# A change to a kernel

A Trainium2 kernel in raw Bass. Each change is traced through the code before it is run; then its result is given, and at the end why.

## The inputs

The reference program's inputs, by name, type and shape:

~~~text
x: float32 [16, 128, 128]
ctx_2048: float32 [16, 128, 256]
itok_Bx1_68_817: int32 [16, 1]
mask_BxS2_if0: int32 [16, 128]
mask_BxS2_fk1: float32 [16, 128]
g_xattn: float32 [4]
g_ffn: float32 [4]
L0_xattn_b: float32 [128]
L0_ffn_Wg: float32 [8, 128]
L0_ffn_bg: float32 [8]
L0_ffn_W1: float32 [8, 512, 128]
L0_ffn_b1: float32 [8, 512]
L0_ffn_W3: float32 [8, 512, 128]
L0_ffn_b3: float32 [8, 512]
L0_ffn_W2: float32 [8, 128, 512]
L0_ffn_b2: float32 [8, 128]
L1_xattn_W_in: float32 [128, 128]
L1_xattn_b_in: float32 [128]
L1_xattn_g_res: float32 [128]
L1_xattn_g_init: float32 [256]
L1_ffn_w1_w: float32 [512, 128]
L1_ffn_w1_s: float32 [512]
L1_ffn_w2_w: float32 [512, 128]
L1_ffn_w2_s: float32 [512]
L1_ffn_h1_w: float32 [512, 512]
L1_ffn_h1_s: float32 [512]
L1_ffn_h2_w: float32 [512, 512]
L1_ffn_h2_s: float32 [512]
L1_ffn_w3_w: float32 [128, 512]
L1_ffn_w3_s: float32 [128]
L2_xattn_W_src: float32 [256, 256]
L2_xattn_b_src: float32 [256]
L2_xattn_W_tgt: float32 [128, 128]
L2_xattn_b_tgt: float32 [128]
L2_xattn_W_out: float32 [128, 256]
L2_xattn_b_out: float32 [128]
L2_ffn_Wg: float32 [128, 8]
L2_ffn_bg: float32 [8]
L2_ffn_W1: float32 [8, 128, 512]
L2_ffn_b1: float32 [8, 512]
L2_ffn_W2: float32 [8, 512, 128]
L2_ffn_b2: float32 [8, 128]
L2_ffn_gamma: float32 [128]
L2_ffn_beta: float32 [128]
L3_xattn_w_qkv: float32 [384, 128]
L3_xattn_w_proj: float32 [128, 128]
L3_xattn_b_proj: float32 [128]
L3_ffn_router_w: float32 [128, 8]
L3_ffn_router_b: float32 [8]
L3_ffn_we_gate: float32 [8, 128, 128]
L3_ffn_we_up: float32 [8, 128, 128]
L3_ffn_we_down: float32 [8, 128, 128]
~~~

## The kernel

This version passes the check below. Parts that the changes do not touch are left out, as marked.

~~~python
from contextlib import ExitStack
import numpy as np
import concourse.bass as bass
from concourse import mybir
F32 = mybir.dt.float32
F32R = mybir.dt.float32r
I32 = mybir.dt.int32
U32 = mybir.dt.uint32
ALU = mybir.AluOpType
ACT = mybir.ActivationFunctionType
AX = mybir.AxisListType
NBAT = 16
# ... lines 13 to 19 left out
VC_COLS = [("b1", 32), ("b3", 32), ("b2", 8), ("w1s", 4), ("w2s", 4), ("h1s", 4), ("h2s", 4), ("w3s", 1),
# ... lines 21 to 25 left out
def places(cols):
    at, out = 0, {}
    for name, n in cols:
        out[name] = (at, at + n)
        at += n
    return out, at
WSP, WSN = places(WS_COLS)
VCP, VCN = places(VC_COLS)
BRP, BRN = places(BR_COLS)
CPP, CPN = places(CP_COLS)
# ... lines 36 to 39 left out
        self.sem = ctx.enter_context(nc.semaphore("s_" + name))
# ... lines 41 to 45 left out
        self.sem = ctx.enter_context(nc.semaphore("s_" + name))
        self.n = 0
    def up(self):
        self.n += 1
        return self.sem, 1
# ... lines 51 to 69 left out
class Kernel:
    def __init__(self, nc, ctx, A, out):
        self.nc, self.ctx, self.A, self.out = nc, ctx, A, out
        self.sig = Names(nc, ctx)
        self.dv, self.po, self.ac = (Chain(nc, ctx, n) for n in ("dve_chain", "pool_chain", "act_chain"))
        self.phase_end = self.sig("phase_end")
        self.phases = 0
        self.SA, self.SB = (ctx.enter_context(nc.psum_tensor(f"banks{i}", [128, 1024], F32)) for i in range(2))
        self.PS = [t[:, 512 * i:512 * i + 512] for t in (self.SA, self.SB) for i in range(2)] + \
                  [ctx.enter_context(nc.psum_tensor(f"bank{i}", [128, 512], F32)) for i in range(4, 8)]
        sb = self.sb
        self.X = sb(ctx, "X", [128, NBAT, 128])
# ... lines 82 to 99 left out
        self.GB = sb(ctx, "GB", [128, 2, 128])
# ... lines 101 to 103 left out
    def sb(self, stack, name, shape, dt=F32):
        return stack.enter_context(self.nc.sbuf_tensor(name, shape, dt))
# ... lines 106 to 120 left out
    def end_phase(self, counts):
# ... lines 122 to 127 left out
        for name, n in counts.items():
# ... lines 129 to 147 left out
        nc, A, sig = self.nc, self.A, self.sig
        sp, act, dve, pool, pe = nc.sync, nc.scalar, nc.vector, nc.gpsimd, nc.tensor
        dv = self.dv
        self.SQ = SQ = self.sb(self.ctx, "SQ", [128, 4, NBAT])
        LI = self.sb(self.ctx, "LI", [128, NBAT], I32)
        CTX, X, BR, VC = self.CTX, self.X, self.BR, self.VC
# ... lines 154 to 175 left out
        mul, add = (1.0 + LN_EPS, LN_EPS * LN_EPS) if rms else (over, over * LN_EPS)
# ... lines 177 to 195 left out
class Heads:
    def __init__(self, K, st, tag, HD, NB, NV, extra=0):
        self.K, self.HD, self.NB, self.NV = K, HD, NB, NV
# ... lines 199 to 202 left out
        self.P = self.NH * NB // 8
        self.WO = 32 * self.NH
        sb = K.sb
        self.QT = sb(st, f"QT{tag}", [128, 4, self.W])
        self.NM = sb(st, f"NM{tag}", [128, 4, self.NH])
        self.NMT = sb(st, f"NMT{tag}", [self.NH, 2, 128])
        self.EE = sb(st, f"EE{tag}", [128, 2, 2 * self.P, 512])
# ... lines 210 to 217 left out
    def init(self, eng, col):
        K = self.K
        eng.wait_ge(*K.sig("cp")(16))
        self.constant_rows(eng, self.QT[:, :, :].rearrange("p i w -> p (i w)"), 4 * self.NG, col).then_inc(K.sig("qc").sem, 1)
    def init_values(self):
        pool, K, HD, po = self.K.nc.gpsimd, self.K, self.HD, self.K.po
# ... lines 224 to 229 left out
        act, K, HD, n = self.K.nc.scalar, self.K, self.HD, self.NV * self.WO // 128
# ... lines 231 to 236 left out
    def counts(self):
        n, f = NBAT, NBAT * self.P
        return {"qc": 1, "sums_made": 1, "s1": f, "m1": f, "nm_turned": n, "nmt": n, "s2": f, "ee": f, "pv": n, "ot": n, "o_turned": n,
                "on": n, "part": self.parted} | {f"q{i}": 16 * 4 for i in range(4)} | {f"qm{i}": 16 * 4 for i in range(4)}
    parted = 0
    def fills(self, n):
        return self.P * n
    def places(self, p, i):
        if self.NB == 2:
            return [(2 * (p // 2) + i, 2 * (p % 2) + m // 2, m % 2) for m in range(4)]
        if self.NG == 2:
            return [(2 * (m // 2) + i, m % 2, 0) for m in range(4)]
        return [(2 * p + i, m, 0) for m in range(4)]
    def weights(self, b, h, kb):
        x, g = (h % 4 + 2) % 4, h // 4
        i = x % 2
        if self.NB == 2:
            p, m = 2 * (x // 2) + g // 2, 2 * (g % 2) + kb
# ... lines 255 to 258 left out
        return self.EE[:, b % 2, 2 * p + i, 128 * m:128 * m + 128]
    def sp_rows(self, row, src, sem):
        return self.K.nc.sync.dma_start(row.rearrange("p (g t) -> p g t", g=self.NG), src).then_inc(sem, 16)
    def sp_queries(self, b, src):
        return self.sp_rows(self.QT[0:128:self.step, b % 4, :], src, self.K.sig(f"q{b % 4}").sem)
    def sp_largest(self, b):
        sp, sig = self.K.nc.sync, self.K.sig
        sp.wait_ge(*sig("nmt")(b + 1))
        row = self.QT[31:128:32, b % 4, :]
        sp.dma_start(row.rearrange("u (g q) -> u g q", g=self.NG), self.NMT[:, b % 2, :]).then_inc(sig(f"qm{b % 4}").sem, 16)
    def queries_in(self, b):
        return self.K.sig(f"q{b % 4}")(16 * (b // 4 + 1))
    def largest_in(self, b):
        return self.K.sig(f"qm{b % 4}")(16 * (b // 4 + 1))
# ... lines 273 to 281 left out
    def pe_largest(self, b, T):
        pe, sig = self.K.nc.tensor, self.K.sig
        pe.wait_ge(*sig("m1")(self.fills(b + 1)))
        return pe.transpose(T[0:self.NH, :], self.NM[:, b % 4, :], self.K.ident)
    def pe_scores(self, p, b1, moving, b3, keys):
        pe, sig, K = self.K.nc.tensor, self.K.sig, self.K
        do1, do3 = 0 <= b1 < NBAT, 0 <= b3 < NBAT
        n1, n3 = self.fills(b1) + p, self.fills(b3) + p
        if do1:
            if p == 0:
                pe.wait_ge(*self.queries_in(b1))
                self.pe_keys_in(b1)
            if n1 >= 1:
                pe.wait_ge(*sig("m1")(n1))
        if do3:
            if p == 0:
                pe.wait_ge(*self.largest_in(b3))
            if n3 >= 1:
                pe.wait_ge(*sig("ee")(n3))
        wide = 128 * self.NB
        for m in range(4):
            if self.NG == 2 and m == 2 and (do1 or do3):
                ins.then_inc(sig("part").sem, 1)
                self.parted += 1
                pe.wait_ge(*sig("part")(self.parted))
            if do1 and m % self.NB == 0:
                for i in range(2):
                    u, g, _ = self.places(p, i)[m]
                    r = slice(32 * u, 32 * u + 31)
                    out = K.SA[:, 512 * i + 128 * m:512 * i + 128 * m + wide]
                    if self.NB == 2:
                        out = out.rearrange("p (a k) -> p a k", a=2)
                    ins = pe.matmul(out, self.QT[r, b1 % 4, 128 * g:128 * g + 128], moving(r, 128 * g), start=True, stop=True)
                if m + self.NB == 4:
                    ins.then_inc(sig("s1").sem, 1)
            if do3:
                for i in range(2):
                    u, g, kb = self.places(p, i)[m]
                    u = (u + 2) % 4
                    r = slice(32 * u, 32 * u + 32)
                    ins = pe.matmul(K.SB[:, 512 * i + 128 * m:512 * i + 128 * m + 128], keys(kb, r, 128 * g),
                                    self.QT[r, b3 % 4, 128 * g:128 * g + 128], start=True, stop=True)
                if m == 3:
                    ins.then_inc(sig("s2").sem, 1)
    def pe_values(self, b, slots, h0, h1):
        pe, sig, NB = self.K.nc.tensor, self.K.sig, self.NB
        pe.wait_ge(*sig("ee")(self.fills(b + 1)))
        for g in range(h0 // 4, h1 // 4):
            for kb in range(NB):
                for u in range(4):
                    h = 4 * g + u
                    ins = pe.matmul(self.K.PS[4][32 * u:32 * u + 32, 128 * g:128 * g + 128],
                                    self.VV[:, slots[kb], 32 * h:32 * h + 32], self.weights(b, h, kb), start=(kb == 0),
                                    stop=(kb == NB - 1))
        return ins
    def pe_out(self, b, T):
        pe, sig = self.K.nc.tensor, self.K.sig
        pe.wait_ge(*sig("ot")(b + 1))
        self.turn(T, self.OT[:, b % 2, 0:self.WO], self.NH // 4).then_inc(sig("o_turned").sem, 1)
    def act_largest(self, b, T):
        act, sig = self.K.nc.scalar, self.K.sig
        act.wait_ge(*sig("nm_turned")(b + 1))
        if b >= 2:
            act.wait_ge(*self.largest_in(b - 2))
        return act.copy(self.NMT[:, b % 2, :], T[0:self.NH, :])
    def act_exp(self, b, p):
        act, sig = self.K.nc.scalar, self.K.sig
        if p == 0 and b >= 2:
            act.wait_ge(*sig("pv")(b - 1))
        act.wait_ge(*sig("s2")(self.fills(b) + p + 1))
        act.activation(self.EE[:, b % 2, 2 * p:2 * p + 2, :].rearrange("p i k -> p (i k)"), self.K.SB[:, :],
                       ACT.Exp).then_inc(sig("ee").sem, 1)
    def act_gather(self, b):
        act, sig = self.K.nc.scalar, self.K.sig
        act.wait_ge(*sig("pv")(b + 1))
# ... lines 357 to 359 left out
    def dve_max(self, b, p):
        dve, sig, src = self.K.nc.vector, self.K.sig, self.K.SA[:, :]
        nm = self.NM[:, b % 4, :]
        if p == 0 and b >= 4:
            dve.wait_ge(*sig("nm_turned")(b - 3))
        if self.NB == 2:
            out = nm.rearrange("p (u g) -> p u g", u=4)[:, 2 * (p // 2):2 * (p // 2) + 2, 2 * (p % 2):2 * (p % 2) + 2]
            src = src.rearrange("p (i g k) -> p i g k", i=2, g=2)
        elif self.NG == 2:
            out = nm.rearrange("p (a i g) -> p i a g", a=2, i=2)
            src = src.rearrange("p (i a g k) -> p i a g k", i=2, a=2, g=2)
        else:
            out, src = nm[:, 8 * p:8 * p + 8], src.rearrange("p (m k) -> p m k", m=8)
        dve.wait_ge(*sig("s1")(self.fills(b) + p + 1))
        dve.tensor_reduce(out, src, AX.X, ALU.max, negate=True).then_inc(sig("m1").sem, 1)
    def dve_out(self, b, T):
        dve, sig, dv, NH, HD = self.K.nc.vector, self.K.sig, self.K.dv, self.NH, self.HD
# ... lines 377 to 384 left out
    def pe_keys_in(self, b):
        raise NotImplementedError
class Heads0(Heads):
    def pe_keys_in(self, b):
        pe, sig = self.K.nc.tensor, self.K.sig
        pe.wait_ge(*sig(f"keys_in{b // 4}")(16))
        if b == 0:
            pe.wait_ge(*sig("key_masks")(16 * 4))
        if b % 4 == 0 and b >= 4:
            pe.wait_ge(*sig("key_masks")(16 * (b + 4)))
class Heads2(Heads):
    def pe_keys_in(self, b):
        pe, sig = self.K.nc.tensor, self.K.sig
        pe.wait_ge(*sig(f"keys_in{b % 4}")(16 * (b // 4 + 1)))
        if b == 0:
            pe.wait_ge(*sig("key_masks")(16 * 4))
class Heads3(Heads):
    def pe_keys_in(self, b):
        pe, sig = self.K.nc.tensor, self.K.sig
# ... lines 404 to 409 stand in the diff
        self.K, self.early = K, early
        self.BMT = K.sb(st, "BMT0", [16, 2, 128])
        self.IT = K.sb(st, "IT0", [16, 1], I32)
        self.ITF = K.sb(st, "ITF0", [16, 1])
        self.B0 = K.sb(st, "B00", [16, 128])
        self.XN = K.sb(st, "XN0", [128, 2, 128])
        self.QC = K.sb(st, "QC0", [128, 2, 128])
        self.EQ, self.SC, self.MT = (K.sb(st, n, [128, 512]) for n in ("EQ", "SC", "MT"))
        self.CB = self.UU = self.EQ
        self.H = Heads0(K, st, "0", 8, 1, 4)
        self.KT = K.sb(st, "KT0", [128, 8, 512])
        self.keys_constant(K.nc.vector, 0)
    def keys_constant(self, eng, g):
        K = self.K
# ... lines 424 to 426 left out
    def counts(self):
        n = NBAT
        return self.H.counts() | {"stats": n, "xn1": n, "x_turned": n, "qcc": n, "vv": n, "x_done": n,
                                  "key_masks": 16 * 16} | {f"kx{i}": 1 for i in range(2)} | \
            {"bm": 1, "itok": 16, "b0": 16} | {f"{n}{i}": 16 for n in ("x", "ctx") for i in range(1, 4)} | \
            {f"dep{n}": 4 for n in ("", "_eq", "_count", "_cb", "_sc", "_mix", "_mt", "_uu", "_sum", "_ms", "_rs")} | {f"keys_in{i}": 16 for i in range(4)}
# ... lines 433 to 435 left out
    def sp_keys(self, g):
        K, sig, sp = self.K, self.K.sig, self.K.nc.sync
        if g < 2:
            sp.wait_ge(*sig(f"kx{g}")(1))
        else:
            sp.wait_ge(*sig("s2")(self.H.fills(4 * g - 4)))
        c = 4 * g % 8
        sp.dma_start(self.KT[0:128:4, c:c + 4, :], K.A["keys"][:, 4 * g:4 * g + 4, :]).then_inc(sig(f"keys_in{g}").sem, 16)
    def sp_masks(self, b0, b1):
        K, sig, sp = self.K, self.K.sig, self.K.nc.sync
        for u in range(4):
            row = 32 * u + 1
            sp.dma_start(self.KT[row:row + 1, b0 % 8:b0 % 8 + b1 - b0, :].rearrange("p b (g k) -> p b g k", g=4),
                         self.BMT[b0:b1, 1, :].unsqueeze(1).to_broadcast([b1 - b0, 4, 128])).then_inc(sig("key_masks").sem, 16)
    def sp(self):
        K, H, sig, sp = self.K, self.H, self.K.sig, self.K.nc.sync
# ... lines 452 to 456 left out
        X, CTX = K.X, K.CTX
        for s in range(0, self.LAST + 1):
# ... lines 459 to 466 left out
            if s < NBAT:
                sp.wait_ge(*sig("qcc")(s + 1))
                if s >= 4:
                    sp.wait_ge(*sig("s2")(H.fills(s - 3)))
# ... lines 471 to 487 left out
    def pe(self):
        K, H, sig, pe = self.K, self.H, self.K.sig, self.K.nc.tensor
        A, B, C = (K.PS[i][:, :] for i in (5, 6, 7))
        read_a, read_b, read_c = [], [], [sig("bidx")(1)]
        for s in range(0, self.LAST + 1):
            b1, b2, b3, b4 = s - 1, s - 2, s - 3, s - 4
            keys = lambda kb, r, c: self.KT[r, b3 % 8, c:c + 128]
            moving = lambda r, c: self.KT[r, b1 % 8, c:c + 128]
            H.pe_scores(0, b1, moving, b3, keys)
# ... lines 497 to 502 left out
            if 0 <= b2 < NBAT:
                for r in read_c:
                    pe.wait_ge(*r)
                H.pe_largest(b2, C[:, 0:128]).then_inc(sig("nm_turned").sem, 1)
                read_c = [sig("nmt")(b2 + 1)]
            if 0 <= b4 < NBAT:
# ... lines 509 to 511 left out
                H.pe_values(b4, [b4 % 4], 0, 16).then_inc(sig("pv").sem, 1)
            H.pe_scores(1, b1, moving, b3, keys)
# ... lines 514 to 519 left out
            if 0 <= g < NGRP:
# ... lines 521 to 530 left out
                else:
                    pe.wait_ge(*sig("dep_mt")(g + 1))
                    pe.wait_ge(*sig("dep_uu")(g + 1))
                    for i in range(4):
                        c = slice(128 * i, 128 * i + 128)
# ... lines 536 to 539 left out
    def act(self):
        K, H, sig, act = self.K, self.H, self.K.sig, self.K.nc.scalar
        A, C = K.PS[5][:, :], K.PS[7][:, :]
        for s in range(0, self.LAST + 1):
            b2, b3, b4 = s - 2, s - 3, s - 4
            if 0 <= b3 < NBAT:
                H.act_exp(b3, 0)
            if s < NBAT:
                act.wait_ge(*sig("x_turned")(s + 1))
                if s >= 2:
                    act.wait_ge(*H.queries_in(s - 2))
# ... lines 551 to 558 left out
            if 0 <= b3 < NBAT:
                H.act_exp(b3, 1)
# ... lines 561 to 568 left out
        K, sig, dve, dv = self.K, self.K.sig, self.K.nc.vector, self.K.dv
# ... lines 570 to 577 left out
    def dve(self):
        K, H, sig, dve, dv = self.K, self.H, self.K.sig, self.K.nc.vector, self.K.dv
# ... lines 580 to 587 left out
        for s in range(0, self.LAST + 1):
            b1, b4 = s - 1, s - 4
            if 0 <= b1 < NBAT:
                H.dve_max(b1, 0)
# ... lines 592 to 598 left out
            if 0 <= b1 < NBAT:
                H.dve_max(b1, 1)
# ... lines 601 to 620 left out
        K, sig, dve, dv, SQ = self.K, self.K.sig, self.K.nc.vector, self.K.dv, self.K.SQ
# ... lines 622 to 627 left out
    def pool_small(self, s):
        K, sig, pool, po = self.K, self.K.sig, self.K.nc.gpsimd, self.K.po
        if s == 0:
            self.keys_constant(pool, 1)
        if s == 6:
            pool.wait_ge(*sig("tg")(1))
            pool.tensor_scalar(K.GB[:, 0, :], K.br("gam"), K.TG[:, 6:7], 1.0, ALU.mult, ALU.mult)
            pool.tensor_scalar(K.GB[:, 1, :], K.br("bet"), K.TG[:, 6:7], 1.0, ALU.mult, ALU.mult).then_inc(sig("gb").sem, 1)
# ... lines 636 to 645 left out
    def dve_depool_start(self, g):
        K, sig, dve, dv = self.K, self.K.sig, self.K.nc.vector, self.K.dv
        st, rs = K.ST[:, 4, :], K.RS[:, 4, :]
        cols = [(4 * g + i, slice(128 * i, 128 * i + 128)) for i in range(4)]
# ... lines 650 to 661 left out
        K, sig, dve, dv = self.K, self.K.sig, self.K.nc.vector, self.K.dv
# ... lines 663 to 676 left out
        K, sig, dve = self.K, self.K.sig, self.K.nc.vector
# ... lines 678 to 684 left out
    def dve_depool(self, g, part):
        K, sig, dve, dv = self.K, self.K.sig, self.K.nc.vector, self.K.dv
        rs = K.RS[:, 4, :]
        cols = [(4 * g + i, slice(128 * i, 128 * i + 128)) for i in range(4)]
# ... lines 689 to 708 left out
        K, sig, pool = self.K, self.K.sig, self.K.nc.gpsimd
        if b >= 2:
            pool.wait_ge(*sig("x_turned")(b - 1))
        src = K.X[:, b, :].rearrange("p (g u) -> p u g", g=4)
        dst = self.XN[:, b % 2, :].rearrange("p (u g) -> p u g", g=4)
        K.pool_normal(b + 1, b % 4, 8.0, dst, src).then_inc(sig("xn1").sem, 1)
    def pool(self):
        K, H, sig, pool = self.K, self.H, self.K.sig, self.K.nc.gpsimd
# ... lines 717 to 721 left out
        for s in range(0, self.LAST + 1):
# ... lines 723 to 725 left out
            if 0 <= bv < NBAT:
                if bv % 4 == 0:
                    pool.wait_ge(*sig(f"ctx{bv // 4}")(16))
                if bv >= 4:
                    pool.wait_ge(*sig("pv")(bv - 3))
# ... lines 731 to 739 left out
class Features:
    def __init__(self, K, XB, banks):
        self.K, self.XB, self.banks = K, XB, banks
    def dve_normal(self, g, n, slot):
        K = self.K
# ... lines 745 to 748 left out
        K, pe = self.K, self.K.nc.tensor
# ... lines 750 to 752 left out
        K, act = self.K, self.K.nc.scalar
        act.wait_ge(*K.sig("xn_turned")(n))
        act.copy(K.XTh[:, 512 * g:512 * g + 512], T).then_inc(K.sig("xt_hi").sem, 1)
    def dve_lo(self, n, g, T):
        K, dve, c = self.K, self.K.nc.vector, slice(512 * g, 512 * g + 512)
        dve.wait_ge(*K.sig("xt_hi")(n))
        dve.tensor_tensor(K.XTl[:, c], T, K.XTh[:, c].bitcast(F32), ALU.subtract).then_inc(K.sig("xt_lo").sem, 1)
class Early:
    def __init__(self, K, st, tag, raw0, src, WN, parts, behind, bank):
        self.K, self.raw0, self.src, self.WN, self.parts = K, raw0, src, WN, parts
# ... lines 763 to 768 left out
    def part(self, k):
        return slice(k * self.WN // self.parts, (k + 1) * self.WN // self.parts)
# ... lines 771 to 774 left out
        K, dve, dv, st = self.K, self.K.nc.vector, self.K.dv, self.K.ST[:, 5 + g, :]
# ... lines 776 to 782 left out
        K, pool, po = self.K, self.K.nc.gpsimd, self.K.po
# ... lines 784 to 792 left out
        K, act = self.K, self.K.nc.scalar
# ... lines 794 to 799 left out
        K, pe = self.K, self.K.nc.tensor
# ... lines 801 to 803 left out
        K, act = self.K, self.K.nc.scalar
        act.wait_ge(*K.sig("xn_turned")(g + 1))
        act.copy(K.XTh[:, 512 * g:512 * g + 512], T).then_inc(K.sig("xt_hi").sem, 1)
    def dve_lo(self, g, T):
        K, dve, c = self.K, self.K.nc.vector, slice(512 * g, 512 * g + 512)
# ... lines 809 to 822 left out
        K, dve = self.K, self.K.nc.vector
# ... lines 824 to 836 left out
        K, pool = self.K, self.K.nc.gpsimd
# ... lines 838 to 844 left out
class Router:
    TILES = 23
    def __init__(self, K, st, tag, raw0, wname, bname, gate, tgcol, behind, bank, chunks):
        self.K, self.tag, self.raw0, self.gate, self.tgcol, self.behind = K, tag, raw0, gate, tgcol, behind
# ... lines 849 to 878 left out
    def counts(self):
        return {"r_consts": 1, "f_stats": 4, "f_rsqrt": 4, "xn": 4, "xn_turned": 4, "r_xt": 4, "logits": 4,
                "logits_read": 4, "w_diff": 2, "w_pow": 2, "sums": 2, "ranked": 2, "rank_read": 2, "pos": 2,
                "xn_out0": 32, "xn_out1": 32, "rows": 4, "columns": 4, "listed": 4, "list": 4,
                "t_sel": 2, "t_made": 2, "table": 2, "w_hi": self.chunks, "w_lo": self.chunks}
    def chunk(self, c):
        raise NotImplementedError
    def act_hi(self, c):
        K, act = self.K, self.K.nc.scalar
        hi, _, src = self.chunk(c)
# ... lines 889 to 892 left out
        K = self.K
        hi, lo, src = self.chunk(c)
# ... lines 895 to 897 left out
        K, sp, sig = self.K, self.K.nc.sync, self.K.sig
# ... lines 899 to 905 left out
        K, sp, sig = self.K, self.K.nc.sync, self.K.sig
# ... lines 907 to 930 left out
        K, pe, sig = self.K, self.K.nc.tensor, self.K.sig
# ... lines 932 to 937 left out
        K, pe, sig = self.K, self.K.nc.tensor, self.K.sig
# ... lines 939 to 949 left out
        K, pe, sig = self.K, self.K.nc.tensor, self.K.sig
# ... lines 951 to 960 left out
        K, pe, sig, n = self.K, self.K.nc.tensor, self.K.sig, 2 * h + j + 1
# ... lines 962 to 972 left out
        K, pe, sig, T, sel = self.K, self.K.nc.tensor, self.K.sig, self.T, self.SEL[0:64, h, 0:self.TILES]
# ... lines 974 to 991 left out
        K, act, sig = self.K, self.K.nc.scalar, self.K.sig
# ... lines 993 to 1001 left out
        K, act, sig = self.K, self.K.nc.scalar, self.K.sig
# ... lines 1003 to 1012 left out
        K, sig, dve = self.K, self.K.sig, self.K.nc.vector
# ... lines 1014 to 1016 left out
    def dve_first(self, h):
        sig, dve, op = self.K.sig, self.K.nc.vector, self.dve_small
# ... lines 1019 to 1025 left out
        op(dve.tensor_reduce(rm[:, 0, :], lg, AX.X, ALU.max))
        op(dve.tensor_tensor(kk, lg, self.m(0), ALU.is_equal))
        op(dve.tensor_tensor(kk, kk, dsc, ALU.mult))
        op(dve.tensor_reduce(rm[:, 1, :], kk, AX.X, ALU.max))
        op(dve.tensor_tensor(o1, kk, self.m(1), ALU.is_equal))
        op(dve.scalar_tensor_tensor(out=lg, in0=o1, scalar=-3e38, in1=lg, op0=ALU.mult, op1=ALU.add))
        op(dve.tensor_reduce(rm[:, 2, :], lg, AX.X, ALU.max))
        dve.tensor_tensor(rm[:, 3, :], rm[:, 2, :], rm[:, 0, :], ALU.subtract).then_inc(sig("w_diff").sem, 1)
    def dve_second(self, h):
        sig, dve, op, rm, b = self.K.sig, self.K.nc.vector, self.dve_small, self.RM, slice(8 * h, 8 * h + 8)
# ... lines 1036 to 1039 left out
        op(dve.tensor_reduce(rm[:, 1, :], kk, AX.X, ALU.max))
        op(dve.tensor_tensor(o2, kk, self.m(1), ALU.is_equal))
        op(dve.tensor_tensor(o, o1, o2, ALU.add))
        dve.tensor_reduce(self.OREP[:, :].rearrange("p (e i) -> p e i", e=E8),
                          o.rearrange("p b e -> p e b").unsqueeze(2).to_broadcast([128, E8, 8, 8]), AX.X,
                          ALU.add).then_inc(sig("sums").sem, 1)
    def dve_weights(self, h):
        K, sig, dve, op = self.K, self.K.sig, self.K.nc.vector, self.dve_small
        rm, b = self.RM, slice(8 * h, 8 * h + 8)
# ... lines 1049 to 1058 left out
    def dve_places(self, h):
        K, sig, dve, op = self.K, self.K.sig, self.K.nc.vector, self.dve_small
        b = slice(8 * h, 8 * h + 8)
# ... lines 1062 to 1066 left out
        for j, o in enumerate((self.O1, self.O2)):
            op(dve.tensor_tensor(self.PR[:, b, :], o[:, b, :], self.R2[:, b, :], ALU.mult))
            op(dve.tensor_reduce(self.PF[:, j, b], self.PR[:, b, :], AX.X, ALU.add))
# ... lines 1070 to 1076 left out
        K, sig, dve, n = self.K, self.K.sig, self.K.nc.vector, 2 * h + j
# ... lines 1078 to 1085 left out
        K, sig, dve, n = self.K, self.K.sig, self.K.nc.vector, 2 * h + j + 1
# ... lines 1087 to 1098 left out
        K, sig, dve, T, n = self.K, self.K.sig, self.K.nc.vector, self.T, self.TILES
# ... lines 1100 to 1105 left out
        K, dve, sig, dv = self.K, self.K.nc.vector, self.K.sig, self.K.dv
# ... lines 1107 to 1137 left out
        K, pool, sig = self.K, self.K.nc.gpsimd, self.K.sig
# ... lines 1139 to 1145 left out
        K, pool, po, sig = self.K, self.K.nc.gpsimd, self.K.po, self.K.sig
# ... lines 1147 to 1166 left out
        K, pool, sig = self.K, self.K.nc.gpsimd, self.K.sig
# ... lines 1168 to 1170 left out
        K, pool, sig, n = self.K, self.K.nc.gpsimd, self.K.sig, 2 * h + j
# ... lines 1172 to 1184 left out
        K = self.K
# ... lines 1186 to 1196 left out
        K = self.K
# ... lines 1198 to 1200 left out
        e, src = c % 8, self.K.raw(self.raw0 + c // 2)[:, 512 * (c % 2):512 * (c % 2) + 512]
# ... lines 1202 to 1207 left out
class Experts:
    def __init__(self, K, st, early, tag, wname, bname, gate, chunks, NW, NC):
        self.K, self.early_part, self.tag, self.raw0, self.src, self.WN = K, early, tag, early.raw0, early.src, early.WN
# ... lines 1211 to 1229 left out
    def counts(self):
        n, w = 32 * self.chunks, self.parts + 7 * self.n_split
        return {"f_stats": 4, "f_rsqrt": 4, "xn": 4, "xn_turned": 4, "xt_hi": 4, "xt_lo": 4, "logits": 4, "logits_read": 1,
                "w_diff": 1, "w_pow": 1, "cw": 1, "c_turned": 1, "ctt": 1, "cw_out": 16, "w_hi": w, "w_lo": w,
                "h1": n, "sg": n, "second": n, "lt": 4, "l_turned": 1, "f_turned": 4,
                "f_read": 4} | {f"cbs{s}": 16 * ((31 - s) // self.NC + 1) for s in range(self.NC)}
# ... lines 1236 to 1238 left out
        K, sp, sig = self.K, self.K.nc.sync, self.K.sig
# ... lines 1240 to 1265 left out
        K = self.K
# ... lines 1267 to 1273 left out
        K, dve = self.K, self.K.nc.vector
# ... lines 1275 to 1279 left out
    def pe_logits(self, g, T):
        K, pe = self.K, self.K.nc.tensor
# ... lines 1282 to 1284 left out
        c = slice(512 * g, 512 * g + 512)
        K.three(pe, T[0:32, :], K.ws(1, self.wname), K.ws(0, self.wname), K.XTh[:, c], K.XTl[:, c]).then_inc(K.sig("logits").sem, 1)
    def act_logits(self, g, T):
        K, act = self.K, self.K.nc.scalar
# ... lines 1289 to 1291 left out
        K, pe = self.K, self.K.nc.tensor
# ... lines 1293 to 1296 left out
    def dve_route(self, step, T):
        K, sig, dve, dv = self.K, self.K.sig, self.K.nc.vector, self.K.dv
# ... lines 1299 to 1315 left out
        if step == 2:
            ins = dve.tensor_reduce(rm[:, 0, :], lg, AX.X, ALU.max)
# ... lines 1318 to 1321 left out
        elif step in (5, 11):
            ins = dve.tensor_reduce(rm[:, 1, :], kk, AX.X, ALU.max)
# ... lines 1324 to 1327 left out
        elif step == 8:
            dve.tensor_reduce(rm[:, 2, :], lg, AX.X, ALU.max).then_inc(*dv.up())
# ... lines 1330 to 1352 left out
        K, pool = self.K, self.K.nc.gpsimd
# ... lines 1354 to 1356 left out
        K, pe = self.K, self.K.nc.tensor
# ... lines 1358 to 1360 left out
        K, act = self.K, self.K.nc.scalar
# ... lines 1362 to 1370 left out
        K, sig, dve = self.K, self.K.sig, self.K.nc.vector
# ... lines 1372 to 1376 left out
class Routed:
# ... lines 1378 to 1380 left out
        self.K, self.R, tag = K, router, router.tag
# ... lines 1382 to 1392 left out
        K.ys = self.ys = [K.nc.dram_tensor(f"ys{tag}{h}", (self.HALF * 128, 128), F32, kind="Internal").ap() for h in range(2)]
    def counts(self):
        n = self.NT
        return self.R.counts() | self.sums.counts() | {
            "b_raw": 16, "bi_hi": 1, "bi": 1, "xt_done": n, "xh": n, "xl": n, "one": n, "h1": n, "sg": n, "t_turned": n,
            "second": n, "y": n, "y_pos": 2} | \
            {f"xg{i}": 16 * len(range(i, n, 4)) for i in range(4)} | {f"ys{i}": 16 * len(range(i, n, 3)) for i in range(3)}
# ... lines 1400 to 1406 left out
        K, sp, sig, R = self.K, self.K.nc.sync, self.K.sig, self.R
# ... lines 1408 to 1416 left out
    def dve_positions(self, h):
        K, dve, sig, R, op = self.K, self.K.nc.vector, self.K.sig, self.R, self.R.dve_small
        tb, b = self.TB[:, h, :], slice(8 * h, 8 * h + 8)
# ... lines 1420 to 1422 left out
        for j, o in enumerate((R.O1, R.O2)):
            op(dve.tensor_tensor(R.PR[:, b, :], o[:, b, :], R.R2[:, b, :], ALU.mult))
            op(dve.tensor_reduce(R.PF[:, j, b], R.PR[:, b, :], AX.X, ALU.add))
# ... lines 1426 to 1623 left out
class Routed0(Routed):
    NB = 1152
    def __init__(self, K, st, router):
        super().__init__(K, st, router, 5, lambda b: K.X[:, b, :])
# ... lines 1628 to 1634 left out
    def counts(self):
        n = self.NT
        return super().counts() | {"h2": n, "tt": n, "st": n, "w2_hi": 8, "w2_lo": 6, "w2_lo_p": 2} | {"w2_in": 16}
# ... lines 1638 to 1645 left out
    def second_weights(self, c):
        a = slice(512 * (c % 2), 512 * (c % 2) + 512)
# ... lines 1648 to 1650 left out
    def act_more(self, a, b):
        K, act, sig = self.K, self.K.nc.scalar, self.K.sig
        for c in range(a, b):
            hi, _, src = self.second_weights(c)
# ... lines 1655 to 1719 left out
class Routed2(Routed):
    NB = 640
    def __init__(self, K, st, router):
        super().__init__(K, st, router, 3, lambda b: K.DEP[:, b, :])
        self.SH, self.SL = (K.sb(st, f"SU{n}2", [128, 2, 512], F32R) for n in "HL")
    def counts(self):
        n = self.NT
        return super().counts() | {"sh": n, "sl": n}
# ... lines 1728 to 1758 left out
    def pe_second(self, t, v):
# ... lines 1760 to 1764 left out
        for k in range(4):
            w = self.R.W2[:, bass.DynSlice(v, 1), k, :].rearrange("p o d -> p (o d)")
            c = slice(128 * k, 128 * k + 128)
# ... lines 1768 to 1771 left out
class Experts3(Experts):
# ... lines 1773 to 1777 left out
    def __init__(self, K, st, early):
        super().__init__(K, st, early, "3", "Wr3", "rb3", False, 1, 3, 8)
# ... lines 1780 to 1783 left out
    def counts(self):
        n = len(self.seq)
        return super().counts() | {"h2": n, "prod": n, "tc": n, "fin": 4, "wd": 16}
# ... lines 1787 to 1808 left out
    def sp(self):
        K, sig = self.K, self.K.sig
        K.nc.sync.dma_start(self.WD[:, :, :], K.A["w3"][:, :, 256:384]).then_inc(sig("wd").sem, 16)
        super().sp()
    def pe(self):
        K, sig, pe = self.K, self.K.sig, self.K.nc.tensor
        N = len(self.seq)
        for i in range(N + 3):
            if i < N:
                e, g, k = self.seq[i]
                c = slice(512 * g, 512 * g + 512)
# ... lines 1820 to 1918 left out
class Sums:
# ... lines 1920 to 1922 left out
    def counts(self):
        return {"summed": self.n} | {f"ga{i}": 32 * self.n // 4 for i in range(4)}
# ... lines 1925 to 1943 left out
class Mlp:
    PIECE = 704
    PIECES = 8
    def __init__(self, K, st, raw0):
# ... lines 1948 to 1954 left out
        self.P = K.sb(st, "GP", [128, 2, 512])
# ... lines 1956 to 1960 left out
    def counts(self):
        return self.sums.counts() | {
            "stats": 8, "rsqrt": 8, "xn": 8, "xn_turned": 8, "xt_hi": 8, "xt_lo": 8, "win": 4, "w1_hi": 16, "w1_lo": 16,
            "m_h": 64, "m_act": 52, "m_prod": 16, "m_hi": 48, "m_lo": 48, "m_y": 4, "m_turned": 4, "m_x": 4}
# ... lines 1965 to 1986 left out
    def pe_win(self, g):
# ... lines 1988 to 1991 left out
        for i in range(4):
            c = slice(512 * g + 128 * i, 512 * g + 128 * i + 128)
# ... lines 1994 to 2009 left out
    def pe_mlp(self, g):
        K, sig, pe = self.K, self.K.sig, self.K.nc.tensor
        c = slice(512 * g, 512 * g + 512)
# ... lines 2013 to 2051 left out
    def act_w1(self, n0, n1):
        K, sig, act = self.K, self.K.sig, self.K.nc.scalar
        for n in range(n0, n1):
# ... lines 2055 to 2085 left out
    def dve_w1(self, n0, n1):
        K, sig, dve = self.K, self.K.sig, self.K.nc.vector
        for n in range(n0, n1):
            k, m = n // 2, 352 * (n % 2)
            w = slice(352 * n, 352 * n + 352)
# ... lines 2091 to 2109 left out
    def dve(self):
# ... lines 2111 to 2123 left out
        for g in range(NGRP):
            f = g + 1
            for k in range(4):
# ... lines 2127 to 2129 left out
                dve.scalar_tensor_tensor(out=self.P[:, n % 2, :], in0=self.bank(16 * g + 2 * k + 1), scalar=K.vc("w2s", k),
# ... lines 2131 to 2134 left out
                self.dve_low(12 * g + k, self.P[:, n % 2, :], self.HH[0][:, k, :, :])
# ... lines 2136 to 2166 left out
    def pool(self):
# ... lines 2168 to 2170 left out
        for g in range(NGRP):
            f = g + 1
            for a in range(12):
                if a < 4:
                    src, hh = self.P[:, (4 * g + a) % 2, :], self.HH[0][:, a, 0, :]
# ... lines 2176 to 2200 left out
class Attn2(Projected):
# ... lines 2202 to 2223 left out
    def counts(self):
        n = NBAT
        return self.H.counts() | {"stats": n, "vv": n, "xn1": n, "x_biased": n, "x_turned": n, "ft": n, "kq": n, "kqc": n,
                                  "quarter": 1, "kx": 1, "neg": 1, "key_masks": 64,
                                  "proj": n, "tv": n, "outp": n, "x_done": n, "pv": n + 1,
                                  "ot": n + 1, "fk": 32} | {f"keys_in{i}": 16 * 4 for i in range(4)}
    def sp(self):
# ... lines 2231 to 2237 left out
        for s in range(0, self.LAST + 1):
            b2 = s - 2
            if s < NBAT:
                sp.wait_ge(*sig("kqc")(s + 1))
                if s >= 4:
                    sp.wait_ge(*sig("s2")(H.fills(s - 3)))
# ... lines 2244 to 2250 left out
    def pe(self):
# ... lines 2252 to 2255 left out
        for s in range(0, self.LAST + 1):
            b1, b2, b3, b4, b5 = (s - i for i in range(1, 6))
            keys = lambda kb, r, c: self.KT[r, b3 % NBAT, c:c + 128]
            moving = lambda r, c: self.KT[r, b1 % NBAT, c:c + 128]
# ... lines 2260 to 2269 left out
            H.pe_scores(0, b1, moving, b3, keys)
# ... lines 2271 to 2278 left out
            if 0 <= b4:
# ... lines 2280 to 2287 left out
                ins.then_inc(sig("pv").sem, 1)
# ... lines 2289 to 2298 left out
            if 0 <= b2 < NBAT:
                for r in read_a:
                    pe.wait_ge(*r)
                H.pe_largest(b2, A[:, 384:512]).then_inc(sig("nm_turned").sem, 1)
# ... lines 2303 to 2314 left out
    def act(self):
        K, H, sig, act = self.K, self.H, self.K.sig, self.K.nc.scalar
        A, O = K.PS[5][:, :], K.PS[4][:, :]
        for s in range(0, self.LAST + 1):
            b2, b3, b4, b5 = (s - i for i in range(2, 6))
# ... lines 2320 to 2327 left out
            if 0 <= b3 < NBAT:
                H.act_exp(b3, 0)
            if 0 <= b4:
                c = slice(0 if b4 < NBAT else 256, 384 if 0 <= b5 else 256)
                act.wait_ge(*sig("pv")(b4 + 1))
# ... lines 2333 to 2340 left out
    def dve_rows(self, b, T):
# ... lines 2342 to 2345 left out
        if b >= 2:
            dve.wait_ge(*sig(f"keys_in{(b - 2) % 4}")(16 * ((b - 2) // 4 + 1)))
            dve.wait_ge(*self.H.queries_in(b - 2))
# ... lines 2349 to 2352 left out
    def dve(self):
# ... lines 2354 to 2360 left out
        for s in range(0, self.LAST + 1):
            b1, b4, b5 = s - 1, s - 4, s - 5
            if 0 <= b1 < NBAT:
                H.dve_max(b1, 0)
# ... lines 2365 to 2382 left out
    def pool(self):
# ... lines 2384 to 2388 left out
        for s in range(0, self.LAST + 1):
            if s + 2 < NBAT:
                self.pool_xn(s + 2)
            if s < NBAT:
                pool.wait_ge(*sig("tv")(s + 1))
                if s >= 4:
                    pool.wait_ge(*sig("pv")(s - 3))
                H.pool_values(s % 4, self.TV[:, s % 2, :], K.MK[:, s:s + 1]).then_inc(sig("vv").sem, 1)
            self.early.pool(s)
class Attn3(Projected):
    LAST = NBAT + 4
    BIAS = "bproj"
    def __init__(self, K, st, early):
        self.K, self.early = K, early
        sb = K.sb
        self.XN = sb(st, "XN6", [128, 2, 128])
        self.FT = sb(st, "FT6", [128, 2, 128])
        self.UT = sb(st, "UT6", [128, 2, 128])
        self.KQ = sb(st, "KQ6", [128, 2, 256])
        self.H = Heads3(K, st, "6", 8, 2, 8)
        self.KT = sb(st, "KT6", [128, NBAT + 4, 512])
        self.sums = Sums(K, K.sb(st, "GA2", [128, 8, 2, 128]), 8, 8, lambda b: K.DEP[:, b, :])
    def dve_sum(self, b):
        K, sig, dve, dv, slot = self.K, self.K.sig, self.K.nc.vector, self.K.dv, (4, 8)[b % 2]
        if b >= 8:
            self.sums.dve(b)
        dve.tensor_tensor(K.X[:, b, :], K.X[:, b, :], K.GB[:, 1, :], ALU.add).then_inc(*dv.up())
        st = K.ST[:, slot, :]
        if b >= 8:
            dve.wait_ge(*sig("summed")(b - 7))
        dve.bn_stats(st[:, 8:14], K.DEP[:, b, :]).then_inc(*dv.up())
        dve.wait_ge(*dv.now())
        dve.bn_aggr(st[:, 0:2], st[:, 8:14]).then_inc(sig("e_stats").sem, 1)
    def pool_root(self, b):
        K, sig, pool, po, slot = self.K, self.K.sig, self.K.nc.gpsimd, self.K.po, (4, 8)[b % 2]
        rs = K.RS[:, slot, 0:1]
        pool.wait_ge(*sig("e_stats")(b + 1))
        pool.tensor_scalar(rs, K.ST[:, slot, 1:2], 1.0, LN_EPS, ALU.mult, ALU.add).then_inc(*po.up())
        pool.wait_ge(*po.now())
        pool.tensor_tensor(rs, rs, K.HALF[:, 0:1], ALU.pow).then_inc(sig("e_rsqrt").sem, 1)
    def dve_mixed(self, b):
        K, sig, dve, dv, slot = self.K, self.K.sig, self.K.nc.vector, self.K.dv, (4, 8)[b % 2]
        r = K.DEP[:, b, :]
        dve.wait_ge(*sig("e_rsqrt")(b + 1))
        dve.scalar_tensor_tensor(out=r, in0=r, scalar=K.ST[:, slot, 0:1], in1=K.GB[:, 0, :], op0=ALU.subtract,
# ... lines 2434 to 2442 left out
    def sp_keys(self, g):
        K, sig, sp = self.K, self.K.sig, self.K.nc.sync
        sp.wait_ge(*sig(f"kx{g}")(1))
        sp.dma_start(self.KT[0:128:4, 4 * g:4 * g + 4, :], K.A["keys"][:, 4 * g:4 * g + 4, :]).then_inc(sig(f"context_in{g}").sem, 16)
    def counts(self):
        n = NBAT
        return self.H.counts() | self.sums.counts() | {"e_stats": n, "e_rsqrt": n, "scaled_q": 1, "stats": n, "vv": n, "vself": n, "xn1": n, "x_biased": n, "x_turned": n,
                                  "u_turned": n, "ft": n, "ut": n, "kq": n, "kqc": n, "proj": n, "outp": n,
                                  "x_done": n} | {f"keys_in{i}": 16 * 4 for i in range(4)} | {f"kx{i}": 1 for i in range(5)} | {f"context_in{i}": 16 for i in range(4)}
    def sp(self):
        K, H, sig, sp = self.K, self.H, self.K.sig, self.K.nc.sync
        self.sp_keys(0)
        for s in range(0, self.LAST + 1):
# ... lines 2456 to 2460 left out
            if s < NBAT:
# ... lines 2462 to 2464 left out
                if s >= 4:
                    sp.wait_ge(*sig("s2")(H.fills(s - 3)))
# ... lines 2467 to 2472 left out
    def pe(self):
# ... lines 2474 to 2476 left out
        for s in range(0, self.LAST + 1):
            b1, b2, b3, b4, b5 = (s - i for i in range(1, 6))
            own1, own3 = NBAT + b1 % 4, NBAT + b3 % 4
            moving = lambda r, c: self.KT[r, b1 % NBAT:own1 + 1:own1 - b1 % NBAT, c:c + 128]
            keys = lambda kb, r, c: self.KT[r, own3 if kb else b3 % NBAT, c:c + 128]
            slots = [b4 % 4, 4 + b4 % 4]
            def scores(j):
                H.pe_scores(j, b1, moving, b3, keys)
            def values(h):
                if 0 <= b4 < NBAT:
# ... lines 2487 to 2492 left out
                    if h == 12:
                        ins.then_inc(sig("pv").sem, 1)
# ... lines 2495 to 2500 left out
            scores(0)
# ... lines 2502 to 2504 left out
            if 0 <= b2 < NBAT:
                H.pe_largest(b2, C[:, 0:128]).then_inc(sig("nm_turned").sem, 1)
# ... lines 2507 to 2509 left out
                pe.transpose(C[:, 128:256], H.ON[:, b5 % 2, 0:128], K.ident).then_inc(sig("u_turned").sem, 1)
                read_c.append(sig("ut")(b5 + 1))
            values(0)
            values(4)
            scores(1)
            if s < NBAT:
                f = self.FT[:, s % 2, :]
                pe.wait_ge(*sig("ft")(s + 1))
                for r in read_b:
                    pe.wait_ge(*r)
                for g in range(2):
                    ins = pe.matmul(B[:, 128 * g:128 * g + 128], K.wt("Wqkv", 128 * g, 128 * g + 128), f, start=True, stop=True)
                ins.then_inc(sig("kq").sem, 1)
                read_b = [sig("kqc")(s + 1)]
            values(8)
            values(12)
            scores(2)
            if s < NBAT:
                pe.matmul(A[:, 128:256], f, K.wt("Wqkv", 256, 384), start=True, stop=True).then_inc(sig("proj").sem, 1)
                read_a = [sig("vself")(s + 1)]
            if 0 <= b5:
                for r in read_c:
                    pe.wait_ge(*r)
                read_c = []
                pe.matmul(C[:, 256:384], self.UT[:, b5 % 2, :], K.wt("Wproj"), start=True, stop=True).then_inc(sig("outp").sem, 1)
                read_c.append(sig("x_done")(b5 + 1))
            self.early.pe(s, read_a)
            if 0 <= b4 < NBAT:
                for r in read_b:
                    pe.wait_ge(*r)
                H.pe_out(b4, B)
                read_b = [sig("on")(b4 + 1)]
            scores(3)
    def act(self):
# ... lines 2544 to 2546 left out
        for s in range(0, self.LAST + 1):
            b2, b3, b4, b5 = (s - i for i in range(2, 6))
            def exps(*js):
                if 0 <= b3 < NBAT:
                    for j in js:
                        H.act_exp(b3, j)
# ... lines 2553 to 2567 left out
            if s < NBAT:
                act.wait_ge(*sig("kq")(s + 1))
                if s >= 2:
                    act.wait_ge(*sig(f"keys_in{(s - 2) % 4}")(16 * ((s - 2) // 4 + 1)))
                    act.wait_ge(*H.queries_in(s - 2))
                act.copy(self.KQ[:, s % 2, :], B[:, 0:256]).then_inc(sig("kqc").sem, 1)
            if 0 <= b4 < NBAT:
                H.act_gather(b4)
            exps(2, 3)
            self.early.act(s)
    def dve(self):
        K, H, sig, dve, dv = self.K, self.H, self.K.sig, self.K.nc.vector, self.K.dv
        A, B, C = (K.PS[i][:, :] for i in (5, 6, 7))
        self.keys_constant(dve, 4)
        self.keys_constant(dve, 0)
        H.constant_rows(dve, H.QT[:, :, :].rearrange("p i w -> p (i w)"), 16, 0.0).then_inc(sig("qc").sem, 1)
        self.dve_sum(0)
        self.dve_sum(1)
        self.dve_mixed(0)
        self.dve_sum(2)
        self.dve_mixed(1)
        for s in range(0, self.LAST + 1):
# ... lines 2590 to 2602 stand in the diff
                if s == 0:
                    dve.wait_ge(*sig("sums_made")(1))
                if s >= 4:
                    dve.wait_ge(*sig("pv")(s - 3))
                dve.tensor_copy(H.rows(H.VV[:, 4 + s % 4, :])[:, :, 0:8],
                                A[:, 128:256].rearrange("p (h d) -> p h d", d=8)).then_inc(sig("vself").sem, 1)
            if 0 <= b5:
                self.dve_result(b5, C[:, 256:384], 3)
            largest(3)
            if 0 <= b4 < NBAT:
                if b4 >= 2:
                    dve.wait_ge(*sig("u_turned")(b4 - 1))
                H.dve_out(b4, B)
            if s < 3:
                self.keys_constant(dve, 1 + s)
            self.early.dve(s)
    def pool(self):
        K, H, sig, pool = self.K, self.H, self.K.sig, self.K.nc.gpsimd
        pool.tensor_scalar(K.wt("Wqkv", 0, 128), K.wt("Wqkv", 0, 128), 8.0 ** -0.5, 1.0, ALU.mult, ALU.mult).then_inc(
            sig("scaled_q").sem, 1)
        self.pool_root(0)
        self.pool_root(1)
        self.pool_xn(0)
# ... lines 2626 to 2628 left out
        for s in range(0, self.LAST + 1):
# ... lines 2630 to 2635 left out
            if s < NBAT:
                if s >= 4:
                    pool.wait_ge(*sig("pv")(s - 3))
                H.pool_values(s % 4, K.CTX[:, s, 128:256], 1.0).then_inc(sig("vv").sem, 1)
            self.early.pool(s)
def programs(P):
    P.sp()
    P.pool()
    P.act()
    P.pe()
    P.dve()
def first_two(K):
    with ExitStack() as both:
        router = Router0(K, both, "0", 0, "Wg0", "bg0", True, 4, 4, 6, 16)
        with ExitStack() as st:
            P = Attn0(K, st, router)
            programs(P)
            K.end_phase(P.counts())
        with ExitStack() as st:
            P = Routed0(K, st, router)
            programs(P)
            K.end_phase(P.counts())
def third_two(K):
    with ExitStack() as both:
        router = Router2(K, both, "2", 19, "Wg2", "bg2", False, None, 5, 6, 16)
        with ExitStack() as st:
            P = Attn2(K, st, router)
            programs(P)
            K.end_phase(P.counts())
        with ExitStack() as st:
            P = Routed2(K, st, router)
            programs(P)
            K.end_phase(P.counts())
def last_two(K):
    with ExitStack() as both:
        K.features(both, "3")
        early = Early(K, both, "3", 27, K.A["w3"], 256, 2, 5, 5)
        with ExitStack() as st:
            P = Attn3(K, st, early)
            programs(P)
            K.end_phase(P.counts())
        with ExitStack() as st:
            P = Experts3(K, st, early)
            programs(P)
            P.sp_out()
def flamingo_kernel(nc, A, out):
    with ExitStack() as ctx:
# ... lines 2683 to 2685 left out
        with ExitStack() as st:
            P = Mlp(K, st, 11)
            programs(P)
            K.end_phase(P.counts())
        third_two(K)
        last_two(K)
def constants():
# ... lines 2693 to 2707 left out
    cpack = np.concatenate([cols[n] for n, _ in CP_COLS], axis=1)
    return np.ascontiguousarray(cpack)
def kernel(**inputs):
# ... lines 2711 to 2730 left out
    vcs = {
        "b1": a["L0_ffn_b1"].reshape(32, 128).T, "b3": a["L0_ffn_b3"].reshape(32, 128).T, "b2": a["L0_ffn_b2"].T,
# ... lines 2733 to 2753 left out
    arrays = {
        "x": tr(a["x"], (1, 0, 2)), "ctx": tr(a["ctx_2048"], (1, 0, 2)),
        "itok": a["itok_Bx1_68_817"].reshape(16, 1), "b0": a["L0_xattn_b"][None, :], "keys": tr(a["ctx_2048"][:, :, 0:128].reshape(16, 128, 4, 32), (3, 0, 2, 1)).reshape(32, 16, 512),
        "fk16": a["mask_BxS2_fk1"], "lens": a["mask_BxS2_if0"].T,
        "wsmall": cat([ws[n] for n, _ in WS_COLS], axis=1), "vcols": cat([vcs[n] for n, _ in VC_COLS], axis=1),
        "brow": cat([brs[n] for n, _ in BR_COLS])[None, :],
# ... lines 2760 to 2777 left out
~~~

## The check

Each version is built for the chip and then run in the instruction-level simulator with its race detector on. The run must end, and the outputs must be finite and agree with the reference within bounds. A version can fail by a data race, a semaphore race, a deadlock, NaN or inf, wrong values, a read of memory that it has not written, or a refusal by the build. The simulator fills memory that was never written with NaN and refuses most reads of bytes that still belong to an earlier tile.

## Change 1, to the kernel above

~~~diff
--- before.py
+++ after.py
@@ -404,6 +404,62 @@
         pe.wait_ge(*sig(f"keys_in{b % 4}")(16 * (b // 4 + 1)))
         if b % 4 == 0:
             pe.wait_ge(*sig(f"context_in{b // 4}")(16))
+    def fills(self, n):
+        return 2 * self.P * n
+    def counts(self):
+        f = 2 * NBAT * self.P
+        return super().counts() | {"s1": f, "m1": f, "s2": f, "ee": f}
+    def pe_scores(self, p, b1, moving, b3, keys):
+        for h in range(2):
+            self.pe_half(p, h, b1, moving, b3, keys)
+    def pe_half(self, p, h, b1, moving, b3, keys):
+        pe, sig, K = self.K.nc.tensor, self.K.sig, self.K
+        do1, do3 = 0 <= b1 < NBAT, 0 <= b3 < NBAT
+        n1, n3 = self.fills(b1) + 2 * p + h, self.fills(b3) + 2 * p + h
+        if do1:
+            if p == 0 and h == 0:
+                pe.wait_ge(*self.queries_in(b1))
+                self.pe_keys_in(b1)
+            if n1 >= 2:
+                pe.wait_ge(*sig("m1")(n1 - 1))
+            for i in range(2):
+                u, g, _ = self.places(p, i)[2 * h]
+                r = slice(32 * u, 32 * u + 31)
+                out = K.SA[:, 512 * i + 256 * h:512 * i + 256 * h + 256].rearrange("p (a k) -> p a k", a=2)
+                ins = pe.matmul(out, self.QT[r, b1 % 4, 128 * g:128 * g + 128], moving(r, 128 * g), start=True, stop=True)
+            ins.then_inc(sig("s1").sem, 1)
+        if do3:
+            if p == 0 and h == 0:
+                pe.wait_ge(*self.largest_in(b3))
+            if n3 >= 2:
+                pe.wait_ge(*sig("ee")(n3 - 1))
+            for m in (2 * h, 2 * h + 1):
+                for i in range(2):
+                    u, g, kb = self.places(p, i)[m]
+                    u = (u + 2) % 4
+                    r = slice(32 * u, 32 * u + 32)
+                    ins = pe.matmul(K.SB[:, 512 * i + 128 * m:512 * i + 128 * m + 128], keys(kb, r, 128 * g),
+                                    self.QT[r, b3 % 4, 128 * g:128 * g + 128], start=True, stop=True)
+            ins.then_inc(sig("s2").sem, 1)
+    def act_exp(self, b, p):
+        act, sig = self.K.nc.scalar, self.K.sig
+        for h in range(2):
+            if p == 0 and h == 0 and b >= 2:
+                act.wait_ge(*sig("pv")(b - 1))
+            act.wait_ge(*sig("s2")(self.fills(b) + 2 * p + h + 1))
+            act.activation(self.EE[:, b % 2, 2 * p:2 * p + 2, 256 * h:256 * h + 256],
+                           self.K.SB[:, :].rearrange("p (i k) -> p i k", i=2)[:, :, 256 * h:256 * h + 256],
+                           ACT.Exp).then_inc(sig("ee").sem, 1)
+    def dve_max(self, b, p, h):
+        dve, sig = self.K.nc.vector, self.K.sig
+        nm = self.NM[:, b % 4, :]
+        if p == 0 and h == 0 and b >= 4:
+            dve.wait_ge(*sig("nm_turned")(b - 3))
+        g = 2 * (p % 2) + h
+        out = nm.rearrange("p (u g) -> p u g", u=4)[:, 2 * (p // 2):2 * (p // 2) + 2, g:g + 1]
+        src = self.K.SA[:, :].rearrange("p (i g k) -> p i g k", i=2, g=2)[:, :, h:h + 1, :]
+        dve.wait_ge(*sig("s1")(self.fills(b) + 2 * p + h + 1))
+        dve.tensor_reduce(out, src, AX.X, ALU.max, negate=True).then_inc(sig("m1").sem, 1)
 class Attn0:
     LAST = NBAT + 3
     def __init__(self, K, st, early):
@@ -2590,13 +2646,14 @@
             b1, b4, b5 = s - 1, s - 4, s - 5
             def largest(j):
                 if 0 <= b1 < NBAT:
-                    H.dve_max(b1, j)
+                    for h in range(2):
+                        H.dve_max(b1, j, h)
             largest(0)
             if s + 2 < NBAT:
                 self.dve_mixed(s + 2)
+            largest(1)
             if s + 3 < NBAT:
                 self.dve_sum(s + 3)
-            largest(1)
             largest(2)
             if s < NBAT:
                 dve.wait_ge(*sig("proj")(s + 1))
~~~

### Trace

1. The hunks, in order.
 - Hunk 1, inside `Heads3`: `fills` becomes `2 * self.P * n`. `counts` overrides s1, m1, s2 and ee. `pe_scores` becomes two `pe_half` calls. `act_exp` and `dve_max` are rewritten per half. Touched: `K.SA` (banks 0 and 1), `K.SB` (banks 2 and 3), `NM`, `EE`, and semaphores s1, m1, s2, ee.
 - Hunk 2, `Attn3.dve`: `largest(j)` calls `H.dve_max(b1, j, h)` for h = 0, 1.
 - The same hunk moves `largest(1)` ahead of `self.dve_sum(s + 3)`.

2. Counts. `Heads3(K, st, "6", 8, 2, 8)` has NB = 2. `dve_max` views nm as (u g) with u = 4 and g = 4, so NH = 16 and `P = 16 * 2 // 8 = 4`. This agrees with `scores(0)` to `scores(3)`. `fills(16)` is 2·4·16 = 128. Each of s1, m1, s2 and ee is raised once per half: 16 batches × 4 × 2 = 128. The new `counts` gives f = 2·16·4 = 128. `Attn3.counts` merges other keys after `H.counts()` and none is one of these four. Consistent.

3. Users of `fills` elsewhere. `pe_largest` waits m1 ≥ `fills(b + 1)` = 8(b+1), which are all halves of batch b. `pe_values` waits ee ≥ 8(b+1). The sync queue waits s2 ≥ `H.fills(s - 3)`, all score halves of batch s-4. All scale together.

4. Shapes. For `dve_max`, src is SA as [128, 2, 2, 256] cut to [128, 2, 1, 256]; the X reduction gives [128, 2, 1]. Out is nm as [128, 4, 4] cut to [128, 2, 1]. For p = 3, h = 1, the cut is u 2:4 and g = 2·1+1 = 3, matching `places(3, i)[2]`, which gives u = 2+i and g = 2·1+1 = 3. For `act_exp`, EE [128, 2, 256] is filled from SB [128, 2, 256] at the same column range, which is where `weights` expects 128·m. ScalarE and VectorE may read PSUM, and the writes go to SBUF. Legal.

5. Matmul shape per half. `out` is SA columns 512i+256h to 512i+256h+256, viewed (2, 128). This lies inside bank i. `moving` gives two 128-column blocks, so 256 columns are streamed. For h = 0 the columns are 0..255 of bank 0 and of bank 1; for h = 1 they are 256..511 of the same two banks. The stationary operand has 128 columns, so every output covers all 128 partitions, hence all four quadrants.

6. Does overwriting a half wait for its reader? Half number n1 waits `if n1 >= 2: pe.wait_ge(*sig("m1")(n1 - 1))`. n1 = 2 (p = 1, h = 0) waits m1 ≥ 1, the reduction of half 0, which had the same columns. n1 = 3 waits m1 ≥ 2. At b1 = 15, p = 3, h = 1, n1 = 127 waits m1 ≥ 126, the reduction of half number 125, again the same columns. Byte for byte, the two halves work as a correct double buffer.

7. Is the other half's reader kept out of the bank? Run b1 = 0, p = 0, at s = 1, where b3 = -2, so `do3` is false. For h = 0, n1 = 0: the queries and keys waits, then two matmuls into columns 0..255 of banks 0 and 1, s1 → 1. For h = 1, n1 = 1: `n1 >= 2` is false, no wait at all, and two matmuls go into columns 256..511 of banks 0 and 1. Meanwhile VectorE passes `dve.wait_ge(*sig("s1")(1))` after the first pair and reads columns 0..255 of banks 0 and 1. Nothing orders that read against the second pair of matmuls. The bytes are disjoint, but bank and partitions are equal.
 The Trainium skill, on PSUM, says that a TensorE write and a VectorE read in one bank × quadrant at once raise `PSUM_COLLISION`, disjoint columns included, and that the hardware neither arbitrates nor stalls. This is a conflict.

8. Does a later wait close it? Take b1 = 5, p = 2, h = 1: n1 = 40 + 5 = 45 and the wait is m1 ≥ 44. Reductions 0..43 are complete. Half number 44 (h = 0) was just written, s1 is 45, and its reduction is free to run while half number 45 is written into banks 0 and 1. The wait is one short of the value that would free the banks. The block replaced had `if n1 >= 1: pe.wait_ge(*sig("m1")(n1))`, where n1 counted whole fills, so all earlier reads of the pair were done before any new write. That order is gone on every trip.

9. The score side. `if n3 >= 2: pe.wait_ge(*sig("ee")(n3 - 1))` has the same form. At b3 = 0, p = 0, h = 1, n3 = 1: no wait. ScalarE passes s2 ≥ 1 and reads SB columns 0..255 and 512..767, in banks 2 and 3, while PE writes columns 256..511 and 768..1023 of those banks. The stationary keys block `c:c + 128` again gives 128 output partitions. PE does wait m1 ≥ n1-1 for its SA half in between, but that orders VectorE and not ScalarE. A second conflict of the same kind.

10. Row tiles. In SA, bank i is written from rows 32u with u = 2·(p//2)+i: row tile 0 in bank 0 for p = 0 and 1, row tile 2 for p = 2 and 3. At p = 2, h = 0 of batch 0, n1 = 4 and the wait is m1 ≥ 3, which covers half number 2. Half number 3 (p = 1, h = 1, row tile 0, bank 0) need not be complete. PE completes matmuls in order, yet those of different row tiles of one tiling mode overlap in time, and the PSUM page says two such row tiles into one bank × quadrant also collide. The old wait on the finished reduction had closed this.

11. Deadlock question: does moving `largest(1)` before `dve_sum(s + 3)` close a cycle? `largest(1)` needs s1 up to 8·b1+4, raised by `scores(1)`. On the PE queue, `values(0)` and `values(4)` stand before it, needing ee of batch b4, from an earlier step. `pe_largest(b2)` needs m1 of batch b2, from the previous step's DVE trips. `dve_sum(s + 3)` feeds `pool_root`, whose printed wait on DVE is `e_stats`, and then `dve_mixed(s + 3)`, which DVE issues in the next step. The printed lines show no wait of `scores(1)` in step s on `dve_sum(s + 3)`. The left-out lines of PE, ACT and pool cannot be checked, but no cycle appears.

12. Neighbours of the new DVE instructions: consecutive reductions write different NM columns and read different halves, with no dependence between them. `NM` reuse is guarded by `nm_turned(b - 3)` at p = 0, h = 0. `EE` reuse is guarded by `pv(b - 1)` at the first half. Both precede the first write of the batch.

13. Weighing. Counts, shapes, byte-level buffering and buffer reuse hold. The halves, however, split the columns of a bank and not the banks, so PE writes the banks that VectorE (step 7) and ScalarE (step 9) are free to read at the same time, on every trip. Step 7 is met first, at s = 1, before any score is exponentiated; step 10 comes later and is less certain. The values would come out right if collisions cost nothing, so what the check should report is the unordered PSUM bank conflict. Forecast: a data race of the bank-conflict kind.

Verdict before the run: it fails with a data race (chance of passing: 9 in 100).

### Result

The version failed with a data race.

~~~text
PsumBankConflict: PSUM bank conflict (core 0): DVE READ(banks0) and the earlier PE WRITE(banks0) both use PSUM bank 0, partitions 0-31, and nothing orders them: the earlier instruction is PE instruction #3965 and engine DVE is only synchronized with PE instructions through #3964.
Prior Instruction I-17006 :  PE Matmult out=[dt.float32@banks0_set+256:[[1024, 128], [1, 256]]] in=[dt.float32@KT6_set+128:[[10240, 31], [8192, 2], [1, 128]], dt.float32@QT6_set+128:[[2048, 31], [1, 128]]] start_tensor_calc=True stop_tensor_calc=True tile_size=(32, 128) tile_position=(0, 0) 
Current Instruction I-19102 : DVE TensorReduce wait:S[s_ctx1]>=135 out=[dt.float32@NM6_set:[[64, 128], [4, 2]]] in=[dt.float32@banks0_set:[[1024, 128], [512, 2], [1, 256]]] op=AluOpType.max axis=AxisListType.X negate=True  update:S[s_dep]++1
~~~

## Trying a fix

Step 7 found it: DVE's TensorReduce over `banks0` column 0 onward meets PE #3965 writing column 256 of bank 0, with DVE synchronized only through #3964. Step 9 names the twin in `K.SB`. A half must be one whole bank, so that the `n - 1` waits guard its previous reader.

~~~diff
--- before.py
+++ after.py
@@ -423,8 +423,8 @@
             if n1 >= 2:
                 pe.wait_ge(*sig("m1")(n1 - 1))
-            for i in range(2):
-                u, g, _ = self.places(p, i)[2 * h]
+            for m in (0, 2):
+                u, g, _ = self.places(p, h)[m]
                 r = slice(32 * u, 32 * u + 31)
-                out = K.SA[:, 512 * i + 256 * h:512 * i + 256 * h + 256].rearrange("p (a k) -> p a k", a=2)
+                out = K.SA[:, 512 * h + 128 * m:512 * h + 128 * m + 256].rearrange("p (a k) -> p a k", a=2)
                 ins = pe.matmul(out, self.QT[r, b1 % 4, 128 * g:128 * g + 128], moving(r, 128 * g), start=True, stop=True)
             ins.then_inc(sig("s1").sem, 1)
@@ -434,11 +434,10 @@
             if n3 >= 2:
                 pe.wait_ge(*sig("ee")(n3 - 1))
-            for m in (2 * h, 2 * h + 1):
-                for i in range(2):
-                    u, g, kb = self.places(p, i)[m]
-                    u = (u + 2) % 4
-                    r = slice(32 * u, 32 * u + 32)
-                    ins = pe.matmul(K.SB[:, 512 * i + 128 * m:512 * i + 128 * m + 128], keys(kb, r, 128 * g),
-                                    self.QT[r, b3 % 4, 128 * g:128 * g + 128], start=True, stop=True)
+            for m in range(4):
+                u, g, kb = self.places(p, h)[m]
+                u = (u + 2) % 4
+                r = slice(32 * u, 32 * u + 32)
+                ins = pe.matmul(K.SB[:, 512 * h + 128 * m:512 * h + 128 * m + 128], keys(kb, r, 128 * g),
+                                self.QT[r, b3 % 4, 128 * g:128 * g + 128], start=True, stop=True)
             ins.then_inc(sig("s2").sem, 1)
     def act_exp(self, b, p):
@@ -448,6 +447,5 @@
                 act.wait_ge(*sig("pv")(b - 1))
             act.wait_ge(*sig("s2")(self.fills(b) + 2 * p + h + 1))
-            act.activation(self.EE[:, b % 2, 2 * p:2 * p + 2, 256 * h:256 * h + 256],
-                           self.K.SB[:, :].rearrange("p (i k) -> p i k", i=2)[:, :, 256 * h:256 * h + 256],
+            act.activation(self.EE[:, b % 2, 2 * p + h, :], self.K.SB[:, 512 * h:512 * h + 512],
                            ACT.Exp).then_inc(sig("ee").sem, 1)
     def dve_max(self, b, p, h):
@@ -456,7 +454,7 @@
         if p == 0 and h == 0 and b >= 4:
             dve.wait_ge(*sig("nm_turned")(b - 3))
-        g = 2 * (p % 2) + h
-        out = nm.rearrange("p (u g) -> p u g", u=4)[:, 2 * (p // 2):2 * (p // 2) + 2, g:g + 1]
-        src = self.K.SA[:, :].rearrange("p (i g k) -> p i g k", i=2, g=2)[:, :, h:h + 1, :]
+        c = 4 * (2 * (p // 2) + h) + 2 * (p % 2)
+        out = nm[:, c:c + 2]
+        src = self.K.SA[:, 512 * h:512 * h + 512].rearrange("p (g k) -> p g k", g=2)
         dve.wait_ge(*sig("s1")(self.fills(b) + 2 * p + h + 1))
         dve.tensor_reduce(out, src, AX.X, ALU.max, negate=True).then_inc(sig("m1").sem, 1)
~~~

Half h now stays in bank h of `SA` and of `SB`. The half two back used that bank, and m1 or ee at n - 1 covers its reader; the other reader is in the other bank. This also closes step 10. All four counts stay 128, and the `NM` and `EE` places are unchanged. The risk left is an order elsewhere that rested on the old, stronger waits, or a cycle through left-out lines and the moved `largest(1)`. Chance of passing: 86 in 100.

The patched version passed the check.

The run confirms that no reported conflict is left with one bank per half, in `SA` and `SB` alike; the patched version was not run on a chip. It cures the fault and keeps the halves, the `n - 1` overlap and the moved `largest(1)`. "A half must be one whole bank" is too strong: column halves with waits on the full n would also order the accesses. The `SB` hunks and that move were not run alone.

## Why change 1 failed

The deciding rule is on the Trainium skill's PSUM page: two engines have to be kept apart by bank × quadrant, so disjoint columns do not help. Before the change, `s1` and `s2` rose only after a whole fill, and PE waited `m1` ≥ `n1` and `ee` ≥ `n3` before the next one.

A chip would be harmed when the accesses overlap: `PSUM_COLLISION`, and mostly wrong data for the reader (chip not run).

The trace in hindsight. The forecast of the trace was right. Step 7 decided it, and its example is the reported pair: batch 0, `p = 0`, the `h = 1` write into bank 0 against the `h = 0` reduction.

The failing run settles step 7. Step 9's ScalarE conflict in `K.SB` and step 10's row-tile overlap were not reported there. The patched version has neither: the previous fill of a bank is the half two back, and the wait on `n - 1` covers its reader. Step 11 rested partly on left-out queue lines; the patched version keeps `largest(1)` ahead of `dve_sum(s + 3)` and ran without a deadlock.

To carry over. When a change signals a PSUM tile in column halves so that a reader overlaps the next write, check one of two things. Either the halves lie in different banks or different quadrants, and each write waits for the last reader of its own half; or, where they share a bank × quadrant, the writer's wait covers every reader of that bank × quadrant, not only the reader of the same columns.
